# A change to a kernel

A Trainium2 kernel in Tile. Each change is traced through the code before it is run; then its result is given, and at the end why.

## The inputs

The reference program's inputs, by name, type and shape:

~~~text
x: float32 [64, 32, 256]
ctx_512: float32 [64, 257, 64]
L0_xattn_Wq: float32 [256, 256]
L0_xattn_Wkv_expand: float32 [512, 64]
L0_xattn_Wout: float32 [256, 256]
L0_attn_g_norm: float32 [256]
L0_attn_Wq: float32 [256, 2048]
L0_attn_Wkv: float32 [256, 256]
L0_attn_Wout: float32 [2048, 256]
L0_attn_g_out: float32 [256]
L0_ffn_Wr: float32 [16, 256]
L0_ffn_br: float32 [16]
L0_ffn_W1: float32 [1024, 256]
L0_ffn_W2: float32 [256, 1024]
L1_xattn_Wq: float32 [2048, 256]
L1_xattn_w_kc_q: float32 [16, 128, 192]
L1_xattn_w_kc_kv: float32 [16, 128, 64]
L1_xattn_W_qr: float32 [16, 192, 64]
L1_xattn_W_kr: float32 [16, 64, 64]
L1_xattn_Wo: float32 [256, 2048]
L1_attn_Wq: float32 [16, 256, 16]
L1_attn_bq: float32 [16, 16]
L1_attn_Wk: float32 [4, 256, 16]
L1_attn_bk: float32 [4, 16]
L1_attn_Wv: float32 [4, 256, 16]
L1_attn_bv: float32 [4, 16]
L1_ffn_router_w: float32 [256, 8]
L1_ffn_gate_w: float32 [8, 256, 512]
L1_ffn_up_w: float32 [8, 256, 512]
L1_ffn_down_w: float32 [8, 512, 256]
~~~

## The kernel

This version passes the check below. Parts that the changes do not touch are left out, as marked.

~~~python
from contextlib import ExitStack
import concourse.bass as bass
import concourse.tile as tile
from concourse import mybir
from concourse._compat import with_exitstack
F32 = mybir.dt.float32
AF = mybir.ActivationFunctionType
ALU = mybir.AluOpType
AX = mybir.AxisListType
PSUM = bass.MemoryType.PSUM
P = 128
B, S, D = 64, 32, 256
NT = B * S // P
NG = NT // 4
KC = D // P
NKV, DC = 257, 64
# ... lines 17 to 27 left out
V_GOUT, V_BR, V_BV, V_GN, V_BQ, V_BK = 0, 256, 272, 336, 338, 340
V_N = 342
def bc(ap, axis, n):
    shape = list(ap.shape)
    shape.insert(axis, n)
    return ap.unsqueeze(axis).to_broadcast(shape)
@with_exitstack
def perceiver_kernel(ctx: ExitStack, tc: tile.TileContext, a: dict, out: bass.AP):
    nc = tc.nc
    const = ctx.enter_context(tc.tile_pool(name="const", bufs=1))
    xtp = ctx.enter_context(tc.tile_pool(name="xtp", bufs=2))
    xnp = ctx.enter_context(tc.tile_pool(name="xnp", bufs=4))
    small = ctx.enter_context(tc.tile_pool(name="small", bufs=4))
    dram = ctx.enter_context(tc.tile_pool(name="dram", bufs=1, space=bass.MemoryType.DRAM))
# ... lines 42 to 44 left out
    wcp = wc.enter_context(tc.tile_pool(name="wcp", bufs=1, side="right"))
    wabp = wab.enter_context(tc.tile_pool(name="wabp", bufs=1, side="right"))
    wa = ExitStack()
    wap = wa.enter_context(tc.tile_pool(name="wap", bufs=1, side="right"))
    def weight(pool, name, shape):
        return pool.tile(shape, F32, name=name)
    def sm(name, shape):
        return small.tile(shape, F32, tag=name.split("_")[0], name=name)
    cst = const.tile([P, C_N], F32, name="cst")
    xf = [const.tile([P, DP], F32, tag=f"x{t}", name=f"x{t}") for t in range(NT)]
    xs = [x[:, :D] for x in xf]
    for t in range(4):
        nc.sync.dma_start(xs[t], a["x"][t * P : (t + 1) * P, :])
# ... lines 58 to 67 left out
    for o in range(KC):
        nc.sync.dma_start(
            a_kv[0:DC, o * P : (o + 1) * P].rearrange("p (r z) -> p r z", r=4),
# ... lines 71 to 74 left out
    def load_ctxa(g):
        src_ = a["ctxa"].rearrange("d (t c) -> d t c", c=P)[:, 4 * g : 4 * g + 4, :]
        nc.sync.dma_start(ctxa[0:DC, 4 * g : 4 * g + 4, :], src_)
        nc.sync.dma_start(ctxa[DC:P, 4 * g : 4 * g + 4, 0:64], src_[:, :, 64:P])
# ... lines 79 to 81 left out
    vec = const.tile([P, V_N], F32, name="vec")
    nc.sync.dma_start(vec, a["vecs"])
    for t in range(4, NT):
        nc.sync.dma_start(xs[t], a["x"][t * P : (t + 1) * P, :])
    for g in range(1, NG):
# ... lines 87 to 106 left out
    def rstd_of(mv, n, name, power=False):
        if power:
            rs = sm(f"lnr_{name}", [P, n])
            nc.gpsimd.tensor_scalar(rs, mv[:, :, 1], EPS, None, ALU.add)
            nc.gpsimd.tensor_tensor(rs, rs, mhalf[:, 0:n], ALU.pow)
            return rs
        ve = sm(f"lnv_{name}", [P, n])
        nc.vector.tensor_scalar_add(ve, mv[:, :, 1], EPS)
        sd = sm(f"lns_{name}", [P, n])
        nc.scalar.activation(sd, ve, AF.Sqrt)
        rs = sm(f"lnr_{name}", [P, n])
        nc.vector.reciprocal(rs, sd)
        return rs
    def stats(mv_slot, src, name):
        st = sm(f"lnb_{name}", [P, 6])
        nc.vector.bn_stats(st, src)
        nc.vector.bn_aggr(mv_slot, st)
    def ln_scale(mv, name, twice=False, power=False):
        rs = rstd_of(mv, 4, name, power)
        if twice:
            v2 = sm(f"lnw_{name}", [P, 4, 2])
            nc.vector.tensor_tensor(v2[:, :, 1], mv[:, :, 1], rs, ALU.mult)
            nc.vector.tensor_tensor(v2[:, :, 1], v2[:, :, 1], rs, ALU.mult)
            rs2 = rstd_of(v2, 4, f"{name}b", power)
            nc.vector.tensor_tensor(rs2, rs2, rs, ALU.mult)
            rs = rs2
        sh = sm(f"lnh_{name}", [P, 4])
        nc.vector.scalar_tensor_tensor(sh, mv[:, :, 0], -1.0, rs, ALU.mult, ALU.mult)
        return rs, sh
    def ln_out(x_, rs, sh, i, name, act=False):
        y = xnp.tile([P, D], F32, tag="xn", name=f"xn_{name}_{i}")
        if act:
            nc.scalar.activation(
                y, x_, AF.Identity, scale=rs[:, i : i + 1], bias=sh[:, i : i + 1]
            )
        else:
            nc.vector.scalar_tensor_tensor(
                y,
                x_,
                rs[:, i : i + 1],
                sh[:, i : i + 1].to_broadcast([P, D]),
                ALU.mult,
                ALU.add,
            )
        return y
    def ln_group(g, name, twice=False, act=False, power=False):
        mv = sm(f"lnm_{name}{g}", [P, 4, 2])
        for i in range(4):
# ... lines 155 to 160 stand in the diff
            tp = ps.tile([P, 512], F32, tag="mm", name=f"tp_{name}{g}_{k}")
            for i in range(4):
                nc.tensor.transpose(
                    tp[:, i * P : (i + 1) * P], xn[i][:, k * P : (k + 1) * P], ident
                )
            if gain is None:
                nc.scalar.copy(xT[:, k, :], tp)
            else:
                nc.scalar.activation(xT[:, k, :], tp, AF.Copy, scale=gain[:, k : k + 1])
        return xT
    def transposed_part(xn, xT, ps, k, name):
        tp = ps.tile([P, 512], F32, tag="mm", name=f"tp_{name}_{k}")
        for i in range(4):
            nc.tensor.transpose(tp[:, i * P : (i + 1) * P], xn[i][:, k * P : (k + 1) * P], ident)
        nc.scalar.copy(xT[:, k, :], tp)
    def softmax_rows(s_ps, t, work, name):
        s = work.tile([P, NH, S], F32, tag="s", name=f"s_{name}{t}")
        nc.vector.scalar_tensor_tensor(
            s.rearrange("p (r h) k -> p r (h k)", r=4),
            s_ps[:, :, :P],
            0.25,
            bc(caus4, 1, 4),
            ALU.mult,
            ALU.add,
        )
        mx = sm(f"mx_{name}{t}", [P, NH])
        nc.vector.tensor_reduce(mx, s, AX.X, ALU.max)
        nc.gpsimd.tensor_tensor(s, s, bc(mx, 2, S), ALU.subtract)
        return s
# ... lines 190 to 198 left out
    nc.vector.tensor_reduce(
        mask2, m8.rearrange("p (r w) -> p w r", r=4), AX.X, ALU.add
    )
    caus4 = const.tile([P, P], F32, name="caus4")
    nc.vector.tensor_copy(caus4.rearrange("p (h k) -> p h k", h=4), bc(caus, 1, 4))
# ... lines 204 to 210 left out
    def scores(s_ps, qT, kd, i):
        for o in range(KC):
            for j in range(4):
                for r in range(4):
                    rs = slice(32 * r, 32 * r + 32)
                    nc.tensor.matmul(
                        s_ps[j * S : (j + 1) * S, r, o * 64 : (o + 1) * 64],
                        qT[rs, o, i * P + j * S : i * P + (j + 1) * S],
                        kd[rs, o % kd.shape[1], 4 * i + j].rearrange("p w k -> p (w k)"),
                        start=True,
                        stop=True,
                        tile_position=(32 * r, 32 * j),
                    )
        return s_ps
    gn = vec[:, V_GN : V_GN + KC]
# ... lines 226 to 228 left out
    mbp = mbw.enter_context(tc.tile_pool(name="mbp", bufs=8))
    wb0 = ExitStack()
    kvp = wb0.enter_context(tc.tile_pool(name="wB0", bufs=2))
    def keys_norm(g):
        latT[g] = ln_group(g, "b", twice=True, act=True, power=g == 0)
    def keys_turn(g, ps):
        latT[g] = transposed(latT[g], ps, g, "b", gain=gn)
    def keys_of(g, ps, part):
        xT = latT[g]
        if part == 0:
            keys[g] = kvp.tile([P, 4, D], F32, tag="kv", name=f"kvb{g}"), sm(f"ssk_b{g}", [P, 4])
        kv, ssk = keys[g]
        for i in range(2 * part, 2 * part + 2):
            kv_ps = ps.tile([P, D], F32, tag="mm", name=f"kvp{g}_{i}")
# ... lines 243 to 251 left out
            junk = kvp.tile([P, P], F32, tag="junk", name=f"junkb{g}_{i}")
            nc.scalar.activation(junk, kv[:, i, :P], AF.Square, accum_out=ssk[:, i : i + 1])
        if part == 1:
            sk = sm(f"sk_b{g}", [P, 4])
            nc.scalar.activation(sk, ssk, AF.Sqrt, bias=keps, scale=1.0 / 16.0)
            rk = sm(f"rk_b{g}", [P, 4])
# ... lines 258 to 263 left out
        kT_ps = ps.tile([P, 512], F32, tag="mm", name=f"kTp{g}")
# ... lines 265 to 269 left out
    with tc.tile_pool(name="wA", bufs=2) as work, tc.tile_pool(
        name="psA", bufs=1, space=PSUM
    ) as ps1, tc.tile_pool(
        name="psA2", bufs=2, space=PSUM
    ) as ps2, tc.manual_schedule(
# ... lines 275 to 280 left out
    ):
# ... lines 282 to 290 left out
        nc.sync.dma_start(c_2, a["c_w2T"].rearrange("(f p) o -> p f o", p=P))
        c_r = const.tile([P, KC, 16], F32, name="c_r")
        nc.sync.dma_start(c_r, a["c_wrT"].rearrange("(k p) o -> p k o", p=P))
        feats, sc, vals, turned, ctxo = {}, {}, {}, {}, {}
        def group(g, part):
            if g >= NG:
                return
            if g not in feats:
                qT = work.tile([P, KC, 512], F32, tag="qT", name=f"qTa{g}")
                kd = work.tile([P, KC, 16, 2, S], F32, tag="kd", name=f"kda{g}")
# ... lines 301 to 308 stand in the diff
                if part == 1:
                    q_ps = ps2.tile([P, 512], F32, tag="mm", name=f"qa{g}_{o}")
                    for k in range(KC):
                        nc.tensor.matmul(
                            q_ps, a_q[:, k, osl], xT[:, k, :], start=(k == 0), stop=(k == KC - 1)
                        )
                    nc.scalar.copy(qT[:, o, :], q_ps)
                if part == 2:
                    k_ps = ps2.tile([P, 512], F32, tag="mm", name=f"ka{g}_{o}")
                    nc.tensor.matmul(
                        k_ps,
                        a_kv[0:DC, osl],
                        ctxa[0:DC, 4 * g : 4 * g + 4, :],
                        start=True,
                        stop=True,
                    )
                    for w in range(2):
                        nc.scalar.activation(
                            kd[:, o, :, w, :],
                            k_ps.rearrange("p (b k) -> p b k", b=16),
                            AF.Copy,
                            scale=mask2[:, w : w + 1],
                        )
        def score(t):
            g, i = divmod(t, 4)
            qT, kd, _ = feats[g]
            s_ps = ps1.tile([P, 4, 512], F32, tag="S", name=f"S_a{t}")
            scores(s_ps, qT, kd, i)
            sc[t] = softmax_rows(s_ps, t, work, "a")
        def power(t):
            nc.scalar.activation(sc[t], sc[t], AF.Exp)
        def share(t):
            s = sc[t]
            su = sm(f"su_a{t}", [P, NH])
            nc.vector.tensor_reduce(su, s, AX.X, ALU.add)
            ri = sm(f"ri_a{t}", [P, NH])
            nc.vector.reciprocal(ri, su)
            nc.gpsimd.tensor_tensor(s, s, bc(ri, 2, S), ALU.mult)
        def values(t):
            vd = vals[t] = work.tile([P, 4, 4, 4, NH], F32, tag="vd", name=f"vda{t}", bufs=3)
            v_ps = [ps2.tile([P, 512], F32, tag="mm", name=f"va{t}_{z}") for z in range(2)]
            for jj in range(2):
                for z in range(2):
                    zs = slice(64 * z, 64 * z + 64)
                    for r in range(4):
                        nc.tensor.matmul(
                            v_ps[z][32 * r : 32 * r + 32, jj * D : (jj + 1) * D],
# ... lines 356 to 361 left out
            for z in range(2):
                for jj in range(2):
                    nc.vector.tensor_tensor(
                        vd[:, 2 * z + jj],
                        v_ps[z][:, jj * D : (jj + 1) * D].rearrange(
                            "p (c h d) -> p c h d", c=4, h=4
                        ),
                        bc(bc(m4, 2, 16), 1, 4),
                        ALU.mult,
                    )
        def gather(t):
            pT, vd = turned.pop(t), vals.pop(t)
            o_ps = ps1.tile([P, KC, P], F32, tag="o", name=f"oa{t}")
# ... lines 375 to 384 left out
            oT = ctxo[t] = work.tile([P, KC, P], F32, tag="oT", name=f"oTa{t}")
            nc.scalar.copy(oT, o_ps)
        def project(t):
            oT = ctxo.pop(t)
            y_ps = ps1.tile([P, D], F32, tag="o", name=f"ya{t}")
            for k in range(KC):
                nc.tensor.matmul(
                    y_ps, oT[:, k, :], a_o[:, k, :], start=(k == 0), stop=(k == KC - 1)
                )
            nc.vector.tensor_add(xs[t], xs[t], y_ps)
# ... lines 395 to 408 stand in the diff
            12: [lambda: keys_of(0, ps2, 0)],
            13: [lambda: keys_of(0, ps2, 1)],
            15: [lambda: turn_keys(0, ps2)],
        }
        for t in range(NT + 2):
            if t + 1 < NT:
                score(t + 1)
            if t > 1:
                project(t - 2)
            if t + 1 < NT:
                values(t + 1)
            if t < NT:
                turned[t] = heads_on_partitions(sc.pop(t), ps1, t, work, "a")
            if t + 1 < NT:
# ... lines 423 to 429 stand in the diff
                step()
    wa.close()
    maskd = [dram.tile([16, 512], F32, name=f"maskd{g}") for g in range(NG)]
    choice = {}
    def choose_norm(g, act=True):
        choice[g] = ln_group(g, "r", act=act)
    def choose_turn(g, ps, work):
        xn = choice[g]
        xT = choice[g] = work.tile([P, KC, 512], F32, tag="xTr", name=f"xTr{g}", bufs=1)
        for k in range(KC):
            tp = ps.tile([P, 512], F32, tag="mm", name=f"tpr{g}_{k}")
# ... lines 441 to 446 left out
    def choose_blocks(g, ps, work):
        xT = choice[g]
        lg = work.tile([P, 4, 16], F32, tag="lg", name=f"lgc{g}", bufs=1)
        l_ps = ps.tile([P, 4, 16], F32, tag="mm", name=f"lpc{g}")
# ... lines 451 to 459 left out
        nc.vector.tensor_tensor(lg, l_ps, bc(vec[:, V_BR : V_BR + 16], 1, 4), ALU.add)
        mx = sm(f"mxc_{g}", [P, 4])
        nc.vector.tensor_reduce(mx, lg, AX.X, ALU.max)
        nc.vector.tensor_tensor(lg, lg, bc(mx, 2, 16), ALU.subtract)
        nc.scalar.activation(lg, lg, AF.Exp)
        su = sm(f"suc_{g}", [P, 4])
        nc.vector.tensor_reduce(su, lg, AX.X, ALU.add)
        ri = sm(f"ric_{g}", [P, 4])
        nc.vector.reciprocal(ri, su)
        nc.vector.tensor_tensor(lg, lg, bc(ri, 2, 16), ALU.mult)
        mask = work.tile([P, 4, 16], F32, tag="mask", name=f"maskc{g}", bufs=1)
        choice[g] = lg, mx, mask
    def choose_best(g, work, rounds):
        lg, mx, mask = choice[g]
        for r in rounds:
            nc.vector.tensor_reduce(mx, lg, AX.X, ALU.max)
            eq = work.tile([P, 4, 16], F32, tag="eq", name=f"eqc{g}_{r}", bufs=1)
            nc.vector.tensor_tensor(eq, lg, bc(mx, 2, 16), ALU.is_equal)
            nc.vector.tensor_tensor(eq, eq, bc(desc, 1, 4), ALU.mult)
            m2 = sm(f"m2c_{g}_{r}", [P, 4])
            nc.vector.tensor_reduce(m2, eq, AX.X, ALU.max)
            one = mask
            if r:
                one = work.tile([P, 4, 16], F32, tag="one", name=f"onec{g}_{r}", bufs=1)
            nc.vector.tensor_tensor(one, eq, bc(m2, 2, 16), ALU.is_equal)
            if r < 3:
                nc.vector.scalar_tensor_tensor(lg, one, -2.0, lg, ALU.mult, ALU.add)
            if r:
                nc.vector.tensor_add(mask, mask, one)
    def choose_store(g, ps, work):
        mask = choice.pop(g)[2]
        mT_ps = ps.tile([16, 512], F32, tag="mm", name=f"mTp{g}")
# ... lines 492 to 502 left out
    def hidden(g, f, xT, mb, h, ps, tag):
        h_ps = ps.tile([P, 512], F32, tag=tag, name=f"hp{g}_{f}")
# ... lines 505 to 514 left out
    def output(g, hs, i, ps, tag):
        y_ps = ps.tile([P, D], F32, tag=tag, name=f"yc{g}_{i}")
# ... lines 517 to 524 left out
        nc.vector.tensor_add(xs[4 * g + i], xs[4 * g + i], y_ps)
    RUNS = ((0, 0, 0, 0, 86), (0, 86, 1, 0, 42), (1, 0, 1, 42, 44), (1, 44, 2, 0, 84))
    LAST = 84
    ctd = dram.tile([DC, B, NKV], F32, name="ctd")
    nad = dram.tile([P, B, 2, DC], F32, name="nad")
    lkd = dram.tile([B, DC], F32, name="lkd")
# ... lines 531 to 534 left out
    for name, col in (("cosN", C_COSN), ("sinN", C_SINN)):
        tab = const.tile([P, 2, DC], F32, name=name)
        for c, p0, r, k0, n_k in RUNS:
            nc.sync.dma_start(
                tab[p0 : p0 + n_k, c, :],
                a["consts"][k0 : k0 + n_k, col + r * DC : col + (r + 1) * DC],
# ... lines 541 to 544 left out
    def fetch(t, work):
# ... lines 546 to 552 left out
        na = work.tile([P, 4, 2, DC], F32, tag="rna", name=f"rna{t}", bufs=1)
# ... lines 554 to 557 left out
    def rotate(t, work):
        ct, rt, na = fetched.pop(t)
        nt = work.tile([P, 4, 2, DC], F32, tag="rnt", name=f"rnt{t}", bufs=1)
        mul = nc.gpsimd.tensor_tensor
        mul(ct, ct, bc(cosT, 1, 2), ALU.mult)
        mul(rt, rt, bc(sinT, 1, 2), ALU.mult)
        mul(ct, ct, rt, ALU.add)
# ... lines 565 to 568 left out
        mul(nt[:, :, :, 0:32], na[:, :, :, 32:64], bc(sinN[:, :, 0:32], 1, 4), ALU.mult)
        mul(nt[:, :, :, 32:64], na[:, :, :, 0:32], bc(sinN[:, :, 32:64], 1, 4), ALU.mult)
        mul(na, na, bc(cosN, 1, 4), ALU.mult)
        mul(na, na, nt, ALU.add)
        nc.sync.dma_start(nad[:, 4 * t : 4 * t + 4], na)
    with tc.tile_pool(name="wB", bufs=2) as work, tc.tile_pool(
        name="psB", bufs=1, space=PSUM
    ) as ps1, tc.tile_pool(name="psB2", bufs=2, space=PSUM) as ps2, tc.manual_schedule(
# ... lines 577 to 582 left out
    ):
        def rotate_last():
            lk, lsw, lco, lsi = (
                work.tile([B, DC], F32, name=f"last{z}", bufs=1) for z in range(4)
# ... lines 587 to 591 left out
            for tab, col in ((lco, C_COSN), (lsi, C_SINN)):
                nc.sync.dma_start(
                    tab,
                    a["consts"][LAST : LAST + 1, col + 2 * DC : col + 3 * DC].to_broadcast([B, DC]),
# ... lines 596 to 598 left out
            nc.gpsimd.tensor_tensor(lk, lk, lsw, ALU.add)
# ... lines 600 to 605 left out
        def query_part(n_):
# ... lines 607 to 609 left out
            if h2 == 0:
                queries[pair] = work.tile([P, NH, 256], F32, tag="qT", name=f"qTb{pair}")
            qT = queries[pair]
            xT = latT[pair // 2]
            c0 = 256 * (pair % 2)
            q_ps = ps2.tile([P, 2, 256], F32, tag="mm", name=f"qb{pair}_{h2}")
# ... lines 616 to 626 left out
            nc.scalar.copy(qT[:, hsl, :], q_ps)
# ... lines 628 to 636 left out
        def similar(t):
            g, i = divmod(t, 4)
            kT = keys[g][0]
            qT, q2 = queries[t // 2], squares.pop(t)
            s_ps = ps1.tile([P, 512], F32, tag="S", name=f"Sb{t}")
            ss_ps = ps1.tile([P, 512], F32, tag="W", name=f"ssb{t}", bufs=4)
            for j in range(4):
                c0 = (t % 2) * P + j * S
                nc.tensor.matmul(
                    s_ps[j * S : (j + 1) * S, :],
                    kT[:, i * P + j * S : i * P + (j + 1) * S],
                    qT[:, :, c0 : c0 + S],
# ... lines 649 to 660 left out
            nc.scalar.activation(rq, ss_ps, AF.Sqrt, bias=qeps, scale=1.0 / 16.0)
            sims[t] = s_ps, rq
        def scale(t):
            s_ps, rq = sims[t]
            nc.vector.reciprocal(rq, rq)
            pT = sims[t] = work.tile([P, 512], F32, tag="pT", name=f"pTb{t}")
            nc.vector.tensor_tensor(pT, s_ps, rq, ALU.mult)
        def power(t):
            nc.scalar.activation(sims[t], sims[t], AF.Exp)
        def share(t):
            pT = sims[t]
            den = ps1.tile([P, 512], F32, tag="W", name=f"denb{t}", bufs=4)
            nc.tensor.matmul(den, blk, pT, start=True, stop=True)
            rd = work.tile([P, 512], F32, tag="rq", name=f"rdb{t}")
            nc.vector.reciprocal(rd, den)
            nc.vector.tensor_tensor(pT, pT, rd, ALU.mult)
        def gather(t):
            g, i = divmod(t, 4)
            kv, pT = keys[g][1], sims.pop(t)
            oT = ctxo[t] = work.tile([P, NH, P], F32, tag="oT", name=f"oTb{t}", bufs=1)
            av = [ps1.tile([P, 512], F32, tag="W", name=f"avb{t}_{j}", bufs=4) for j in range(4)]
# ... lines 682 to 691 left out
        def project(t):
            oT = ctxo.pop(t)
            y_ps = outs[t] = ps1.tile([P, D], F32, tag="y", name=f"yb{t}")
# ... lines 695 to 698 left out
        def norm_stats(t):
            mv = sm(f"lnm_bo{t}", [P, 1, 2])
            stats(mv[:, 0, :], outs[t], f"bo{t}")
            ve = sm(f"lnv_bo{t}", [P, 1])
            nc.vector.tensor_scalar_add(ve, mv[:, :, 1], EPS)
            sd = sm(f"lns_bo{t}", [P, 1])
            nc.scalar.activation(sd, ve, AF.Sqrt)
            outs[t] = outs[t], mv, sd
        def norm_out(t):
            y_ps, mv, sd = outs.pop(t)
            rs = sm(f"lnr_bo{t}", [P, 1])
# ... lines 710 to 712 left out
            nc.gpsimd.tensor_tensor(yn, yn, vec[:, V_GOUT : V_GOUT + D], ALU.mult)
            nc.gpsimd.tensor_tensor(xs[t], xs[t], yn, ALU.add)
        AHEAD = 10
# ... lines 716 to 721 left out
        steps = {}
        def at(slot, place, fn):
            steps.setdefault((slot, place), []).append(fn)
        for g in range(1, NG):
# ... lines 726 to 731 left out
        for g in range(NG - 1):
# ... lines 733 to 739 left out
        def ff_late():
            for fn in late:
                fn()
# ... lines 743 to 745 left out
        def ff_hidden(f):
            if f == 0:
                ff["h"] = work.tile([P, 8, 512], F32, tag="qT", name="hc0")
# ... lines 749 to 751 left out
        def spread(g):
            mb = []
            for f in range(8):
                mb.append(mbp.tile([P, 512], F32, tag="mb", name=f"mb{g}_{f}"))
# ... lines 756 to 759 left out
        at(11, 5, lambda: ff.update(xn=ln_group(0, "c", act=True)))
        at(12, 2, ff_begin)
        for f, (slot, place) in enumerate(
            ((13, 2), (13, 3), (14, 0), (14, 1), (14, 2), (14, 3), (15, 0), (15, 1))
        ):
            at(slot, place, lambda f=f: ff_hidden(f))
        for i, (slot, place) in enumerate(((15, 2), (15, 3), (16, 0), (16, 1))):
            at(slot, place, lambda i=i: ff_output(i))
        at(15, 5, lambda: ff.update(xn1=ln_group(1, "c", act=True)))
        at(16, 2, lambda: ff.update(xT1=transposed(ff["xn1"], ps2, 1, "c")))
        for t in range(NT + 1):
            parts = [AHEAD + 4 * t + z for z in range(4)]
            def place(z):
                if z < 4:
                    query_part(parts[z])
                for step in steps.get((t, z), ()):
# ... lines 776 to 787 left out
            if t < NT:
                power(t)
# ... lines 790 to 794 left out
            if t < NT:
                share(t)
# ... lines 797 to 807 left out
        for step in steps.get((NT + 1, 2), ()):
# ... lines 809 to 812 left out
    wdp = wd.enter_context(tc.tile_pool(name="wdp", bufs=1, side="right"))
    wd1 = ExitStack()
    w1 = wd1.enter_context(tc.tile_pool(name="wD1", bufs=1))
    with tc.tile_pool(name="wC", bufs=2) as work, tc.tile_pool(
        name="psC", bufs=2, space=PSUM
    ) as ps2, tc.manual_schedule(
        engines={mybir.EngineType.PE, mybir.EngineType.Activation}
    ):
# ... lines 821 to 826 left out
        d_kr = weight(wdp, "d_kr", [DC, NH, DC])
        nc.sync.dma_start(d_kr, a["d_kr"])
        d_rt = []
        for z in range(2):
            d_rt.append(weight(wdp, f"d_rt{z}", [DC, 8, 192]))
            nc.sync.dma_start(d_rt[z], a["d_rt"][:, 8 * z : 8 * z + 8, :])
        d_c = weight(wdp, "d_c", [P, NH, DC])
        nc.sync.dma_start(d_c, a["d_c"])
        m = w1.tile([P, KC, NH * DC], F32, name="d_m")
        n = w1.tile([P, NH // 2, D], F32, name="d_n")
        t1 = w1.tile([P, 2, NH, DC], F32, tag="t1", name="d_t1")[0:96]
        t2 = work.tile([P, NH, DC], F32, name="d_t2", bufs=1)
        zs, lkb, lkT = d_q[:, 0:8, :], d_q[:, 8, 0:P], d_q[:, 8, P:D]
        def chain_1(z, c):
            p_ps = ps2.tile([96, 8, DC], F32, tag="w", name=f"t1p{z}_{c}")
# ... lines 842 to 850 left out
        def chain_2(z):
            p_ps = ps2.tile([P, 8, DC], F32, tag="w", name=f"t2p{z}")
# ... lines 853 to 862 left out
        def chain_m(z, k):
            p_ps = ps2.tile([P, 8, DC], F32, tag="w", name=f"mp{z}_{k}")
# ... lines 865 to 886 left out
        def last_load():
            nc.vector.memset(lkb, 0.0)
            for hh in range(2):
                nc.sync.dma_start(lkb[hh * B : hh * B + B, hh * DC : hh * DC + DC], lkd)
# ... lines 891 to 916 left out
        def d_queries(gh, r2, ps, tag):
            xT = latT[gh // 2]
            c0 = 256 * (gh % 2)
            q_ps = ps.tile([P, 2, 256], F32, tag=tag, name=f"qd{gh}_{r2}")
# ... lines 921 to 941 left out
        rot0 = d_context(
            0, w1.tile([P, 4, NKV], F32, name="ct_d0"), w1.tile([P, 4, 2, DC], F32, name="na_d0")
        )
        for g in range(1, NG):
            hs = []
            for f in range(8):
                hs.append(work.tile([P, 512], F32, tag="h", name=f"hc{g}_{f}", bufs=9))
                hidden(g, f, xT, mb[f], hs[f], ps2, "h")()
            if g == 1:
                mb = spread(2)
                xn = ln_group(2, "c", power=True)
# ... lines 953 to 955 left out
            if g == 3:
                xn = ln_group(0, "d", power=True)
# ... lines 958 to 984 left out
    with mbw, wd1:
        wd.close()
        wc.close()
        wep = ctx.enter_context(tc.tile_pool(name="wep", bufs=1, side="right"))
        with tc.tile_pool(name="wD", bufs=2) as work, tc.tile_pool(
            name="psD", bufs=1, space=PSUM
        ) as ps1, tc.tile_pool(
            name="psD2", bufs=2, space=PSUM
        ) as ps2, tc.manual_schedule(engines={mybir.EngineType.PE}):
            we0 = ExitStack()
            e_w = we0.enter_context(tc.tile_pool(name="wE0", bufs=2, side="right"))
            feats = {}
            vd = [
                e_w.tile([P, 4, 4, 4, NH + 1], F32, name=f"vde{z}", bufs=1) for z in range(3)
            ]
            def e_values():
                for vd_ in vd:
                    nc.gpsimd.memset(vd_, 0.0)
# ... lines 1003 to 1013 stand in the diff
                    e_w.tile([P, 1, 16, 2, S], F32, tag="kd", name=f"kde{g}"),
                    xtp.tile([P, KC, 512], F32, tag="xT", name=f"xT_e{g}"),
                )
            def e_features(g, part, o, ps):
                qT, kd, xT = feats[g]
                if part == 2 and o > 0:
                    return
                q_ps = ps.tile([P, 512], F32, tag="mm", name=f"qe{g}_{o}_{part}")
                for k in range(KC):
                    nc.tensor.matmul(
                        q_ps,
                        (e_q if part == 1 else e_k)[:, k, o * P : (o + 1) * P],
                        xT[:, k, :],
                        start=(k == 0),
                        stop=(k == KC - 1),
                    )
                if part == 1:
                    nc.scalar.activation(
                        qT[:, o, :], q_ps, AF.Identity, bias=e_b[:, 0, o : o + 1]
                    )
                else:
                    for w in range(2):
                        nc.scalar.activation(
                            kd[:, o, :, w, :],
                            q_ps.rearrange("p (b k) -> p b k", b=16),
                            AF.Identity,
                            scale=mask2[:, w : w + 1],
                            bias=e_bk[:, o, w : w + 1],
                        )
# ... lines 1043 to 1053 left out
            nc.vector.tensor_reduce(of4, ident.rearrange("p (z k) -> p z k", k=4), AX.X, ALU.add)
            nc.vector.tensor_reduce(
                maskj, of4.rearrange("p (r j) -> p j r", r=4)[:, 0:4], AX.X, ALU.add
# ... lines 1057 to 1061 left out
            def last_part(t, o_ps):
# ... lines 1063 to 1073 left out
                nc.vector.tensor_tensor(
                    lastT[t], bc(o_ps[:, 1, 0:S], 1, 4), bc(maskj, 2, S), ALU.mult
                )
            def rotated(t):
                last_keys(t)
                rot[t] = d_context(
                    t,
                    work.tile([P, 4, NKV], F32, tag="ct", name=f"ct{t}", bufs=3),
                    work.tile([P, 4, 2, DC], F32, tag="na", name=f"na{t}", bufs=3),
                )
            def query_part(gh, r2):
                if r2 == 0:
                    queries[gh] = work.tile([P, 8, 8, S], F32, tag="qT", name=f"qTd{gh}")
                d_queries(gh, r2, ps1, "mm")
            def score(b):
                ct = rot[b // 4][0]
                qT = queries[b // 8]
                probs[b] = pb = work.tile([P, 2, 2, NKV], F32, tag="pp", name=f"pp{b}", bufs=3)
                for u in range(2):
                    s_ps = ps2.tile([P, 2, 512], F32, tag="S", name=f"Sd{b}_{u}")
                    for hh in range(2):
                        hs = slice(64 * hh, 64 * hh + 64)
                        nc.tensor.matmul(
                            s_ps[:, hh, :NKV],
                            qT[hs, b % 8, 4 * u : 4 * u + 4, :],
# ... lines 1099 to 1102 left out
                    nm = sm(f"nm_{b}_{u}", [P, 2])
                    nc.vector.tensor_reduce(nm, s_ps[:, :, :NKV], AX.X, ALU.max, negate=True)
                    pp = pb[:, u]
                    sd = sm(f"sd_{b}_{u}", [P, 2])
                    for hh in range(2):
                        nc.scalar.activation(
                            pp[:, hh, :],
                            s_ps[:, hh, :NKV],
                            AF.Exp,
                            bias=nm[:, hh : hh + 1],
                            accum_out=sd[:, hh : hh + 1],
                        )
                    rd = sm(f"rd_{b}_{u}", [P, 2])
                    nc.vector.reciprocal(rd, sd)
                    nc.vector.tensor_tensor(pp, pp, bc(rd, 2, NKV), ALU.mult)
# ... lines 1118 to 1124 left out
            def turn(b):
                pT = work.tile([P, 2, 512], F32, tag="pT", name=f"pTd{b}")
                for c in range(2):
                    pt = ps2.tile([P, 512], F32, tag="PT", name=f"pt{b}_{c}")
# ... lines 1129 to 1139 left out
                o_ps = ps1.tile([P, 2, 256], F32, tag="o", name=f"od{b}")
# ... lines 1141 to 1144 left out
            def gather(b):
# ... lines 1146 to 1148 left out
                na, (pT, o_ps) = rot[t][1], probsT.pop(b)
# ... lines 1150 to 1162 left out
            def project(t):
                co = ctxo.pop(t)
                y_ps = ps1.tile([P, D], F32, tag="mm", name=f"yd{t}")
# ... lines 1166 to 1169 left out
                nc.tensor.matmul(
                    y_ps,
                    lastT.pop(t).rearrange("p j q -> p (j q)"),
# ... lines 1173 to 1176 left out
                nc.vector.tensor_add(xs[t], xs[t], y_ps)
            last_keys(0)
            score(0)
            rotated(1)
            fetch(NT // 2, work)
            steps, lat = {}, {}
            for g in range(1, NG):
                b0 = 16 * (g - 1)
                steps[b0 + 1] = lambda g=g: lat.update({g: ln_group(g, "d", power=g == 3)})
                def half(k, g=g):
                    if k == 0:
                        latT[g] = xtp.tile([P, KC, 512], F32, tag="xT", name=f"xT_d{g}")
                    transposed_part(lat[g], latT[g], ps1, k, f"d{g}")
# ... lines 1190 to 1200 stand in the diff
                    if z < KC
                    else e_features(0, z // KC, z % KC, ps1)
                )
            for b in range(NB + 2):
                if b % 4 == 1 and b // 4 + 2 < NT:
                    rotated(b // 4 + 2)
                if b % 4 == 2 and b // 4 < NT // 2:
                    rotate(b // 4 + NT // 2, work)
                    if b // 4 + 1 < NT // 2:
                        fetch(b // 4 + 1 + NT // 2, work)
# ... lines 1211 to 1214 left out
                if b % 4 == 3 or b == NB - 2:
                    r0 = b // 4 * NE * P if b % 4 == 3 else NE * B * S
                    nc.sync.dma_start(
                        srt[r0 : r0 + NE * P].rearrange("(j p) c -> p j c", p=P), bc(pad, 1, NE)
                    )
                if b in steps:
                    steps[b]()
# ... lines 1222 to 1227 left out
                elif b == NB:
                    last_part(NT - 1, ps1.tile([P, 2, 256], F32, tag="o", name="odl"))
                if b == 40:
                    nc.gpsimd.tensor_tensor(e_bk, bc(e_b[:, 1], 2, 2), bc(mask2, 1, KC), ALU.mult)
                if b == 16:
# ... lines 1233 to 1256 left out
                    e_v = wep.tile([P, KC, DC], F32, name="e_v")
# ... lines 1258 to 1260 left out
    fwp = ctx.enter_context(tc.tile_pool(name="fwp", bufs=1))
# ... lines 1262 to 1270 left out
    w1 = ctx.enter_context(tc.tile_pool(name="wF1", bufs=1))
# ... lines 1272 to 1281 left out
    nc.vector.memset(one, 1.0)
    n128 = numbers("n128", [[P, NT]], 0, NT)
    ntile = numbers("ntile", [[P, NS]], 0, NS)
    token = numbers("token", [[P, NT]], 1, NT)
    base = numbers("base", [[B * S, NE]], 0, NE)
    oh = w1.tile([P, NT, NE], F32, name="oh")
    cum = w1.tile([P, NT + 1, NE], F32, name="cum")
    nc.vector.memset(cum[:, 0, :], 0.0)
    slots = w1.tile([P, NT], mybir.dt.uint32, name="slots")
    for t in range(NT):
# ... lines 1292 to 1298 stand in the diff
            mybir.EngineType.Activation,
        }
# ... lines 1301 to 1341 stand in the diff
                        nc.tensor.matmul(
                            v_ps[32 * r : 32 * r + 32, j, :],
                            feats[g][2][:, k, i * P + j * S : i * P + (j + 1) * S],
                            e_v[:, k, :],
                            start=(k == 0),
                            stop=(k == KC - 1),
                        )
            return v_ps
        def place_values(t, v_ps):
            for r in range(4):
                rs = slice(32 * r, 32 * r + 32)
                dst = vd[t % 3][rs].rearrange("p j c h d -> p (j c) h d")[:, :, r, :NH]
                src = v_ps[rs].rearrange("p j (c d) -> p (j c) d", c=4)
                if r == 0:
                    nc.vector.tensor_copy(dst, src)
                else:
                    nc.scalar.copy(dst, src)
        def gather(t):
            pT = turned.pop(t)
            o_ps = ps1.tile([P, NH, NH + 1], F32, tag="o", name=f"oe{t}")
# ... lines 1362 to 1370 left out
            ri = sm(f"ri_e{t}", [P, NH])
            nc.vector.reciprocal(ri, o_ps[:, :, NH])
            on = work.tile([P, D], F32, tag="on", name=f"one{t}", bufs=1)
            nc.vector.tensor_tensor(
                on.rearrange("p (h d) -> p h d", h=NH), o_ps[:, :, :NH], bc(ri, 2, 16), ALU.mult
            )
            nc.gpsimd.tensor_tensor(xs[t], xs[t], on, ALU.add)
        rows = {}
        sent = []
        def route_stats(t):
            g, i = divmod(t, 4)
            if i == 0:
                rows[g] = sm(f"lnf_{g}", [P, 4, 2])
            stats(rows[g][:, i, :], xs[t], f"f{t}")
        def route_norm(ts):
# ... lines 1386 to 1388 left out
            sc2 = sm(f"lnq_f{ts[0]}", [P, 4, 2])
# ... lines 1390 to 1395 left out
            for i, t in enumerate(ts):
                y = xnp.tile([P, D], F32, tag="xn", name=f"xn_f{t}")
                nc.scalar.activation(
                    y, xs[t], AF.Identity, scale=sc2[:, i, 0:1], bias=sc2[:, i, 1:2]
# ... lines 1400 to 1402 left out
        def route_turn(ts):
            xn = rows[ts]
            xT = rows[ts] = work.tile([P, KC, 512], F32, tag="xTf", name=f"xTf{ts[0]}", bufs=1)
            for k in range(KC):
                tp = ps2.tile([P, 512], F32, tag="mm", name=f"tpf{ts[0]}_{k}")
# ... lines 1408 to 1412 left out
        def route(ts):
            n_, t0 = len(ts), ts[0]
            xT = rows.pop(ts)
            l_ps = ps2.tile([P, n_, NE], F32, tag="mm", name=f"lpf{t0}")
# ... lines 1417 to 1425 left out
            rt = sm(f"rtf_{t0}", [P, n_, NE])
# ... lines 1427 to 1429 left out
            mx = sm(f"mxf_{t0}", [P, n_])
            nc.vector.tensor_reduce(mx, rt, AX.X, ALU.max)
            nc.vector.tensor_tensor(rt, rt, bc(mx, 2, NE), ALU.is_equal)
            nc.vector.tensor_tensor(rt, rt, bc(desc[:, 0:NE], 1, n_), ALU.mult)
            m2 = sm(f"m2f_{t0}", [P, n_])
            nc.vector.tensor_reduce(m2, rt, AX.X, ALU.max)
            nc.vector.tensor_tensor(
                oh[:, t0 : t0 + n_, :], rt, bc(m2, 2, NE), ALU.is_equal
# ... lines 1438 to 1441 left out
        def send(ts):
            n_ = len(ts)
            gs = slice(ts[0], ts[0] + n_)
            rank = ps2.tile([P, n_ * NE], F32, tag="mm", name=f"rank{ts[0]}")
# ... lines 1446 to 1451 left out
            sl = sm(f"slr_{ts[0]}", [P, n_, NE])
            nc.vector.tensor_tensor(
                sl, rank.rearrange("p (t e) -> p t e", e=NE), bc(base, 1, n_), ALU.add
            )
            nc.vector.tensor_tensor(sl, sl, oh[:, gs, :], ALU.mult)
            slf = sm(f"slf_{ts[0]}", [P, n_])
            nc.vector.tensor_reduce(slf, sl, AX.X, ALU.add)
# ... lines 1459 to 1469 left out
        def count():
            cnt = ps2.tile([P, NE], F32, tag="mm", name="cnt")
            nc.tensor.matmul(cnt, one, cum[:, NT, :], start=True, stop=True)
            n_t = w1.tile([P, NE, NT], F32, name="n_t")
            nc.vector.tensor_tensor(n_t, bc(cnt, 2, NT), bc(n128, 1, NE), ALU.is_gt)
            tiles = w1.tile([P, NE], F32, name="tiles")
            nc.vector.tensor_reduce(tiles, n_t, AX.X, ALU.add)
            nc.vector.tensor_scalar_mul(tiles, tiles, float(P))
            last = w1.tile([P, NE], F32, name="last")
            nc.vector.tensor_tensor_scan(last, one[:, 0:NE], tiles, 0.0, ALU.mult, ALU.add)
            L = NE - 1
            te = w1.tile([P, NS, L], F32, name="te")
            nc.vector.tensor_tensor(te, bc(ntile, 2, L), bc(last[:, 0:L], 1, NS), ALU.is_ge)
            tef = w1.tile([P, NS], F32, name="tef")
            nc.vector.tensor_reduce(tef, te, AX.X, ALU.add)
            nc.vector.tensor_tensor(te, te, bc(tiles[:, 0:L], 1, NS), ALU.mult)
            row = w1.tile([P, NS], F32, name="row")
            nc.vector.tensor_reduce(row, te, AX.X, ALU.add)
            nc.vector.tensor_sub(row, ntile, row)
            nc.vector.scalar_tensor_tensor(row, tef, float(B * S), row, ALU.mult, ALU.add)
# ... lines 1490 to 1497 left out
            for z, step in enumerate((route_norm, route_turn, route, send)):
                routing[4 * g + 5 + z] = [(step, tuple(range(4 * g, 4 * g + 4)))]
        most, rest = (12, 13, 14), (15,)
        routing[15].append((route_norm, most))
        routing[16] += [(route_turn, most), (route_norm, rest)]
        routing[17] = [
            (route, most), (route_turn, rest), (send, most), (route, rest), (send, rest)
        ]
        v_ps = {}
# ... lines 1507 to 1535 stand in the diff
            step(ts)
        rowi, tei = count()
    we0.close()
    with tc.tile_pool(name="wF", bufs=2) as work:
        landed = mybir.DependencyInfo(mybir.DependencyClass.Sync, mybir.DependencyReason.DATA)
        with tc.tile_pool(name="psF", bufs=2, space=PSUM) as ps2, tc.manual_schedule(
            engines={mybir.EngineType.PE}
        ):
            def fetch_rows(j):
# ... lines 1545 to 1549 left out
                xn = work.tile([P, D], F32, tag="xn", name=f"xns{j}")
                nc.vector.tensor_scalar(
                    xn, r[:, :D], r[:, D + 2 : D + 3], r[:, D + 3 : D + 4], ALU.mult, ALU.add
# ... lines 1553 to 1579 left out
            def down(j, r, ti, off, hT):
# ... lines 1581 to 1590 left out
                nc.vector.scalar_tensor_tensor(
                    o, y_ps, r[:, D + 1 : D + 2], r[:, :D], ALU.mult, ALU.add
# ... lines 1593 to 1603 left out
            for j in range(NS + 1):
# ... lines 1605 to 1619 left out
                if j > 0:
                    r, ti, _ = rows_of.pop(j - 1)
                    down(j - 1, r, ti, *made.pop(j - 1))
def _constants(np):
# ... lines 1624 to 1632 left out
    inv = f(1.0) / np.power(f(10000.0), np.arange(0, DC, 2, dtype=f) / f(DC), dtype=f)
# ... lines 1634 to 1636 left out
    sin[:, : DC // 2] *= -1
# ... lines 1638 to 1640 left out
    pad = np.zeros((1, DC), f)
# ... lines 1642 to 1648 left out
def kernel(**inputs):
# ... lines 1650 to 1659 left out
    vecs[:, V_BV : V_BV + DC] = i["L1_attn_bv"].reshape(1, DC)
# ... lines 1661 to 1663 left out
    ctxn = np.zeros((B, NKV + 1, DC), dt)
    ctxn[:, :NKV] = ctx
    arrays = {
# ... lines 1667 to 1670 left out
        "ctxa": ctx[:, :S, :].transpose(2, 0, 1).reshape(DC, B * S),
# ... lines 1672 to 1689 left out
        "e_wk": i["L1_attn_Wk"].transpose(1, 0, 2).reshape(D, DC),
        "e_wv": i["L1_attn_Wv"].transpose(1, 0, 2).reshape(D, DC),
# ... lines 1692 to 1706 left out
~~~

## The check

Each version is built for the chip and then run in the instruction-level simulator with its race detector on. The run must end, and the outputs must be finite and agree with the reference within bounds. A version can fail by a data race, a semaphore race, a deadlock, NaN or inf, wrong values, a read of memory that it has not written, or a refusal by the build. The simulator fills memory that was never written with NaN and refuses most reads of bytes that still belong to an earlier tile. Tile gives a tile its slot at its first write; tiles of one tag take their slots in the order in which the code first writes them, while other ready work may be reordered; a deadlock over slots is found when the kernel is built. The race detector takes semaphore waits and drains, with what follows from them, as order. Queue order serves between TensorE's matmuls and transposes, except in the row-tile case below; on another engine it does not order a compute instruction's write after an earlier compute instruction's read, whatever the distance. It also counts as data races, when nothing orders them, two engines on one PSUM bank and 32-partition quadrant, reads included; two matmuls from different row tiles of one tiling mode into one bank and quadrant; and two Pool instructions in which different Q7 cores both read or both write the same 16 partitions, the cores being counted from each operand's start partition. A wait on an engine's compute instruction covers its earlier compute instructions. Most reads of SBUF or PSUM bytes last written under another tensor's name are refused, padding included.

## Change 1, to the kernel above

~~~diff
--- before.py
+++ after.py
@@ -155,6 +155,19 @@
             stats(mv[:, i, :], xs[4 * g + i], f"{name}{g}_{i}")
         rs, sh = ln_scale(mv, f"{name}{g}", twice, power)
         return [ln_out(xs[4 * g + i], rs, sh, i, f"{name}{g}", act) for i in range(4)]
+    def norm(g, part, name, mvs, lat):
+        if g >= NG:
+            return
+        two = range(2 * (part % 2), 2 * (part % 2) + 2)
+        if part == 0:
+            mvs[g], lat[g] = sm(f"lnm_{name}{g}", [P, 4, 2]), []
+        if part < 2:
+            for i in two:
+                stats(mvs[g][:, i, :], xs[4 * g + i], f"{name}{g}_{i}")
+        else:
+            lat[g] += [ln_out(xs[4 * g + i], *mvs[g], i, f"{name}{g}") for i in two]
+        if part == 1:
+            mvs[g] = ln_scale(mvs[g], f"{name}{g}", power=True)
     def transposed(xn, ps, g, name, gain=None):
         xT = xtp.tile([P, KC, 512], F32, tag="xT", name=f"xT_{name}{g}")
         for k in range(KC):
@@ -301,8 +314,6 @@
                 feats[g] = [qT, kd, None]
             if part == 0:
                 feats[g][2] = transposed(lat.pop(g), ps2, g, "a")
-            if part == 3 and g + 1 < NG:
-                lat[g + 1] = ln_group(g + 1, "a", power=True)
             qT, kd, xT = feats[g]
             for o in range(KC):
                 osl = slice(o * P, (o + 1) * P)
@@ -395,14 +406,14 @@
         warm = ps2.tile([P, 256], F32, tag="mm", name="warm")
         for _ in range(18):
             nc.tensor.matmul(warm, pad[:, 0:P], pad[:, 0:256], start=True, stop=True)
-        lat = {0: ln_group(0, "a", power=True)}
+        lat, mvs = {0: ln_group(0, "a", power=True)}, {}
         for part in (0, 1, 2):
             group(0, part)
         score(0)
         values(0)
         power(0)
+        share(0)
         lat[1] = ln_group(1, "a", power=True)
-        share(0)
         first = {
             9: [lambda: keys_norm(0)],
             11: [lambda: keys_turn(0, ps2)],
@@ -423,7 +434,8 @@
                 power(t + 1)
             if 1 <= t <= NT:
                 gather(t - 1)
-            group(t // 4 + 1, t % 4)
+            group(t // 4 + 1, (2, 0, 1, 3)[t % 4])
+            norm(t // 4 + 2, t % 4, "a", mvs, lat)
             if t + 1 < NT:
                 share(t + 1)
             for step in first.get(t, ()):
@@ -1003,11 +1015,10 @@
                     nc.gpsimd.tensor_copy(
                         vd_.rearrange("p j c h d -> p (j c) h d")[:, :, :, NH], bc(m4, 1, 16)
                     )
-            def e_bias(g):
-                for t in range(4 * g, 4 * g + 4):
-                    x4 = xs[t].rearrange("p (c h d) -> p c h d", c=4, h=4)
-                    bv = vec[:, V_BV : V_BV + DC].rearrange("p (c d) -> p c d", c=4)
-                    nc.gpsimd.tensor_tensor(x4, x4, bc(bv, 2, 4), ALU.add)
+            def e_bias(t):
+                x4 = xs[t].rearrange("p (c h d) -> p c h d", c=4, h=4)
+                bv = vec[:, V_BV : V_BV + DC].rearrange("p (c d) -> p c d", c=4)
+                nc.gpsimd.tensor_tensor(x4, x4, bc(bv, 2, 4), ALU.add)
             def e_group_start(g):
                 feats[g] = (
                     e_w.tile([P, KC, 512], F32, tag="qT", name=f"qTe{g}"),
@@ -1190,11 +1201,11 @@
                 steps[b0 + 3] = lambda half=half: half(0)
                 steps[b0 + 7] = lambda half=half: half(1)
             steps[48] = lambda: lat.update(e=ln_group(0, "e", power=True))
-            steps[49] = lambda: e_bias(0)
+            steps[49] = lambda: [e_bias(t) for t in range(4)]
             steps[53] = e_values
             steps[50] = lambda: e_group_start(0)
             steps[61] = lambda: lat.update(e1=ln_group(1, "e", power=True))
-            steps[62] = lambda: e_bias(1)
+            steps[62] = lambda: [e_bias(t) for t in range(4, 8)]
             for z, b_ in enumerate((51, 55, 56, 58, 59)):
                 steps[b_] = lambda z=z: (
                     transposed_part(lat["e"], feats[0][2], ps1, z, "e0")
@@ -1292,7 +1303,7 @@
         nc.gpsimd.tensor_copy(xf[t][:, D : D + 1], token[:, t : t + 1])
     with tc.tile_pool(name="wE", bufs=2) as work, tc.tile_pool(
         name="psE", bufs=1, space=PSUM
-    ) as ps1, tc.tile_pool(name="psE2", bufs=2, space=PSUM) as ps2, tc.manual_schedule(
+    ) as ps1, tc.tile_pool(name="psE2", bufs=1, space=PSUM) as ps2, tc.manual_schedule(
         engines={
             mybir.EngineType.PE,
             mybir.EngineType.DVE,
@@ -1301,41 +1312,30 @@
     ):
         sc, turned, mvs = {}, {}, {}
         lat[1] = lat["e1"]
-        s_all = ps1.tile([P, 4, 512], F32, name="S_e")
         def group(g, part):
-            if g >= NG:
-                return
+            if g >= NG or part == 3:
+                return []
             if part == 0:
                 e_group_start(g)
-                for k in range(KC):
-                    transposed_part(lat.pop(g) if k else lat[g], feats[g][2], ps2, k, f"e{g}")
-            if part in (1, 2):
-                for o in range(KC):
-                    e_features(g, part, o, ps2)
-        def norm(g, part):
-            if g >= NG:
-                return
-            if part == 0:
-                mvs[g] = sm(f"lnm_e{g}", [P, 4, 2])
-            if part < 2:
-                for i in (2 * part, 2 * part + 1):
-                    stats(mvs[g][:, i, :], xs[4 * g + i], f"e{g}_{i}")
-            if part == 1:
-                mvs[g] = ln_scale(mvs[g], f"e{g}", power=True)
-            if part == 2:
-                lat[g] = [ln_out(xs[4 * g + i], *mvs[g], i, f"e{g}") for i in range(4)]
-            if part == 3:
-                e_bias(g)
+                return [
+                    lambda k=k: transposed_part(lat[g], feats[g][2], ps2, k, f"e{g}")
+                    for k in range(KC)
+                ]
+            return [lambda o=o: e_features(g, part, o, ps2) for o in range(KC)]
+        def bias(g, part):
+            for i in range(2 * part, 2 * part + 2):
+                e_bias(4 * g + i)
         def score(t):
             g, i = divmod(t, 4)
             qT, kd, xT = feats[g]
-            scores(s_all, qT, kd, i)
-            sc[t] = softmax_rows(s_all, t, work, "e")
+            s_ps = ps1.tile([P, 4, 512], F32, tag="S", name=f"S_e{t}")
+            scores(s_ps, qT, kd, i)
+            sc[t] = softmax_rows(s_ps, t, work, "e")
         def power(t):
             nc.scalar.activation(sc[t], sc[t], AF.Exp)
         def values(t):
             g, i = divmod(t, 4)
-            v_ps = s_all[:, t % 2, P : P + 4 * DC].rearrange("p (j d) -> p j d", j=4)
+            v_ps = ps1.tile([P, 4, DC], F32, tag="v", name=f"ve{t}")
             for j in range(4):
                 for k in range(KC):
                     for r in range(4):
@@ -1507,29 +1507,34 @@
         score(0)
         v_ps[0] = values(0)
         power(0)
-        group(1, 0)
-        group(1, 1)
+        for fn in group(1, 0) + group(1, 1):
+            fn()
         place_values(0, v_ps.pop(0))
         for t in range(NT + 1):
+            parts = group(t // 4 + 1, t % 4) if t > 1 else []
             if t + 1 < NT:
                 score(t + 1)
+            for fn in parts[:1]:
+                fn()
             if t > 0:
                 gather(t - 1)
+            for fn in parts[1:]:
+                fn()
             if t + 1 < NT:
                 v_ps[t + 1] = values(t + 1)
+            if t + 1 < NT:
+                power(t + 1)
             if t < NT:
                 turned[t] = heads_on_partitions(sc.pop(t), ps1, t, work, "e")
+            norm(t // 4 + 2, t % 4, "e", mvs, lat)
+            if t % 4 in (0, 3) and 0 < (t + 1) // 4 < NG - 1:
+                bias((t + 1) // 4 + 1, t % 4 == 0)
             if t + 1 < NT:
-                power(t + 1)
-            if t > 1:
-                group(t // 4 + 1, t % 4)
-            norm(t // 4 + 2, t % 4)
+                place_values(t + 1, v_ps.pop(t + 1))
             if t >= NT - 1:
                 route_stats(t - 1)
             for step, ts in routing.get(t, ()):
                 step(ts)
-            if t + 1 < NT:
-                place_values(t + 1, v_ps.pop(t + 1))
             if 0 < t < NT - 1:
                 route_stats(t - 1)
         for step, ts in routing[NT + 1]:
~~~

### Trace

1. The hunks in order.
- New `norm(g, part, name, mvs, lat)`: tags `lnm`, `lnb`, `lnr`, `lnh` (4 buffers each) and `xn` (4 buffers).
- wA `group`: the part-3 `ln_group` goes.
- wA prologue: `mvs` is added, and `share(0)` precedes `ln_group(1)`.
- wA loop: part order (2, 0, 1, 3), plus a `norm` call.
- `e_bias(t)` handles one tile; `steps[49]` and `steps[62]` call it four times each.
- wE: `psE2` drops from 2 buffers to 1.
- wE: `S_e` becomes a tile per t, values get tag `v`, `group` returns lambdas, `bias` is new.
- wE loop: `norm`, `bias` and `place_values` now stand before the routing steps.

2. wA parts. Can part 2 run before part 0? At t=0 `group(1, 2)` creates `feats[1] = [qT, kd, None]`. Part 2 reads only `a_kv`, `ctxa` and `mask2`, so `xT = None` is not touched. At t=1 part 0 transposes `lat.pop(1)`, and at t=2 part 1 fills qT. `score(4)` is issued at t=3, after all three. The middle group has the same shape: t=4, 5, 6, then `score(8)` at t=7.

3. wA normalisation. `norm(2, ·)` runs at t=0..3 and `norm(3, ·)` at t=4..7; from t=8 on g=4 returns. Stats of tiles 0,1 come at part 0 and of 2,3 at part 1. Part 1 then replaces `mvs[g]` by `(rs, sh)`, and parts 2 and 3 each write two `xn`. Group 2 is consumed at t=5, group 3 at t=9. Are four `xn` slots enough? a1 is transposed at t=1, before a2 is written at t=2 and 3; a2 is transposed at t=5, before a3 at t=6. `keys_norm(0)` at t=9 stands after `group(3, 0)`. `xs[8..15]` is first changed by `project(8)` at t=10, after its normalisation. Moving `share(0)` only puts it before work that does not feed it.

4. Bias. Is each tile biased once, after its normalisation? t=3 gives `bias(2, False)`, tiles 8 and 9, normalised at t=2. t=4 gives tiles 10 and 11, normalised at t=3. t=7 and t=8 do group 3. At t=0, 11, 12, 15 and 16 the quotient `(t + 1) // 4` is 0, 3, 3, 4 and 4, which the condition excludes. Groups 0 and 1 stay in wD. The sums are right.

5. PSUM space in wE. `S` is 4 x 2 KiB, four banks. `v` is 4·64·4 = 1024 B, one bank. `o` is 16·17·4 = 1088 B, one bank. `mm` is now one bank, which makes seven. The tile of `heads_on_partitions` is in unseen lines, but in wA it fits beside S 4, o 1 and mm 2, so it adds at most one: eight at most.

6. New `v` bank. In `values`, K is 128, so no row tiles meet there. Each j finishes its two k before the next j's `start` clears the quadrant's bits, so finished sums stay. `place_values` reads quadrant 0 on VectorE and quadrants 1 to 3 on ScalarE. The Trainium skill's PSUM page says different quadrants of one bank do not collide.

7. One `mm` buffer in the ordinary group work. The first lambda writes its tile, a ScalarE copy empties it, and the second lambda writes after `gather`. The ScalarE copy needs only those transposes and other work written before it. `e_features` part 2 returns for o > 0. No cycle there.

8. `xn` slots in wE. Routing puts `route_norm((0..3))` at t=5 and `route_turn` at t=6 (`routing[4 * g + 5 + z]`). Group 2's four tiles are written at t=2 and 3 and transposed at t=4 by `group(2, 0)`. At t=5 ScalarE writes four `xn_f` tiles, filling all slots. At t=6 `norm(3, 2, "e", ...)` calls `ln_out` without `act`, a VectorE write of `xn_e3_0`, before `for step, ts in routing.get(t, ())`. That write waits until an `xn_f` tile is released, which needs both the k=0 and k=1 transposes of `route_turn` at the same trip.

9. Does that wait close a cycle? VectorE, PE and Activation are under `manual_schedule`, so each is taken here to keep program order. In the old code `tpf0_0` and `tpf0_1` took two `mm` slots, so PE could issue both sets of transposes without an evacuation between them, and VectorE was freed. Now `tpf0_1` needs the single `mm` slot, so the evacuation of `tpf0_0` must come first. The evacuating line is left out (lines 1408 to 1412).

10. The two cases for that evacuation.
- On VectorE, it stands behind the waiting `ln_out`, and the cycle is closed.
- On ScalarE, it stands behind `place_values(7)`, which the change moved before the routing steps. There `r == 0` is `nc.vector.tensor_copy` and r=1..3 are `nc.scalar.copy`, all reading the one `v` bank. Tile serialises any same-bank pair of two engines within a tensor, so the ScalarE copy of r=1 waits for the VectorE copy of r=0. That copy is behind `ln_out`.

The ring is then: `ln_out` waits for the k=1 transposes, these for the `tpf0_0` copy, this for ScalarE's r=1 copy, this for VectorE's r=0 copy, and this for `ln_out`. The ScalarE case would stay open only if Tile tracked quadrants within the bank.

11. Remaining places. `lat[g]` without `pop` only keeps Python references. `place_values(t + 1)` writes `vd[(t + 1) % 3]`, last read by `gather(t - 2)` one trip before. At t=7 `norm(3, 3)` would find slots already freed. `route_norm` at t=9 follows `group(3, 0)` at t=8. `lnr` and `lnh` hold few live tiles against four buffers.

12. Weighing. Values, bias counts and bank totals close. The place left is t=6 of wE: four `xn` slots held by `xn_f`, one `mm` slot, and `place_values` ahead of routing. With bank-wide serialisation the ring does not depend on timing, and the build would find it as a slot deadlock. The doubt is the tracker's granularity and the hidden evacuating engine. The forecast is a deadlock.

Verdict before the run: it deadlocks (chance of passing: 42 in 100).

### Result

The version deadlocked.

~~~text
DeadlockException: Deadlock detected!
Tile xn_e3_0_10242 (needed by I-10243, InstTensorScalarPtr from kernel.py::143) is waiting for a slot of tag 'xn' of pool 'xnp' (bufs=4); all of that tag's slots are held by xn_f0_10120, xn_f1_10123, xn_f2_10126, xn_f3_10129.
Tile tpf0_1_10257 (needed by I-10258, InstMatmult from kernel.py::1409) is waiting for a slot of tag 'mm' of pool 'psE2' (bufs=1); all of that tag's slots are held by tpf0_0_10251.
If the tiles on a line above must be live at the same time, raise bufs= for their tag or give some of them another tag.
  line 1708, in kernel: with tile.TileContext(nc) as tc:
~~~

## Trying a fix

Steps 8 to 10 found it: `xn_e3_0` waits at bufs=4 behind `xn_f0` to `xn_f3`, and `tpf0_1` at bufs=1 behind `tpf0_0`. The single `psE2` buffer set it off. The repair must put `route_turn` before that `ln_out` in VectorE's order; PSUM stays unchanged.

~~~diff
--- before.py
+++ after.py
@@ -1527,5 +1527,4 @@
             if t < NT:
                 turned[t] = heads_on_partitions(sc.pop(t), ps1, t, work, "e")
-            norm(t // 4 + 2, t % 4, "e", mvs, lat)
             if t % 4 in (0, 3) and 0 < (t + 1) // 4 < NG - 1:
                 bias((t + 1) // 4 + 1, t % 4 == 0)
@@ -1536,4 +1535,5 @@
             for step, ts in routing.get(t, ()):
                 step(ts)
+            norm(t // 4 + 2, t % 4, "e", mvs, lat)
             if 0 < t < NT - 1:
                 route_stats(t - 1)
~~~

At t=6 `place_values(7)` and `route_turn` now precede `xn_e3_0`, so neither copy of `tpf0_0` nor the VectorE copy stands behind it. Group 3 is still written at t=6 and 7, transposed at t=8, and each bias comes a trip after its normalisation. No tile or bank is added. The remaining risk is a fault hidden until now, in the left-out routing lines with one `mm` buffer or in the simulator; passing is likely. Chance of passing: 80 in 100.

The patched version passed the check.

The patched version passed, which confirms that the order at t=6 closes the ring; it was not run on a chip. The patch cures the fault and keeps every hunk's aim; VectorE gives up starting `norm` before the routing steps at t=5 to 7. "The repair must put `route_turn` before that `ln_out`" is too strong: two more `xn` slots would also let both `ln_out` writes of that `norm` call go ahead, if SBUF has room; with only one more, the second write, `xn_e3_1`, would wait in the same place. The run does not show which engine empties `tpf0_0`, since those lines are left out. If it is ScalarE, the single `psE2` buffer did not set the ring off alone: by step 10 the ring then also needs the move of `place_values` ahead of the routing steps.

## Why change 1 failed

A tile takes its slot at its first write, as the check states, and what follows a waiting write on a manually scheduled engine waits with it. The second half is read from `manual_schedule` and fits both runs. Before the change `bufs=2` gave the second k of `route_turn` its own slot, so its transposes needed no copy first, though `norm` already stood before routing.

On a chip. The build stops while the instructions are being ordered, so no program exists and nothing reaches a chip.

The trace in hindsight. The forecast was right. Step 8 decided it, and step 9 added the one `mm` slot; both hold.

Steps 9 and 10 rested on the left-out evacuation, and the ScalarE branch of step 10 also on a reading that Tile orders the `v` bank whole. The result settles that the ring closes, not by which engine. Step 5's total of at most eight banks leaned on an unseen tile; the patched version builds with the same pools. No second fault showed.

To carry over. When a pool loses a buffer, list each place where two of its tiles were written in a row without an evacuation between them, and check whether the evacuation that the second tile now needs waits, by program order on a manually scheduled engine or through another engine's wait, behind a write that waits for a slot which is freed only after the second of those tiles is written.
